# A change to a kernel

A Trainium2 kernel in raw Bass. Each change is traced through the code before it is run; then its result is given, and at the end why.

## The inputs

From the reference program:

~~~python
kernel_name = 'mk_sandwich_d1_jaxref_r4_401f01'
_drawn_inputs = setup_inputs
def setup_inputs(seed: int=0):
    np.random.seed(seed)
    _w = jnp.asarray
    def _L0_attn_setup():
        import jax, jax.numpy as jnp
        import numpy as np
        EMBED_DIM = 256
        NUM_HEADS = 16
        HEAD_DIM = EMBED_DIM // NUM_HEADS
        BATCH = 2
        SEQ = 512
        key = jax.random.key(seed)
        ks = jax.random.split(key, 9)
        f16 = jnp.float16
        def w(k):
            return (jax.random.normal(k, (EMBED_DIM, EMBED_DIM), dtype=jnp.float32) * 0.02).astype(f16)
        def b(k):
            return (jax.random.normal(k, (EMBED_DIM,), dtype=jnp.float32) * 0.02).astype(f16)
        hidden = (jax.random.normal(ks[0], (BATCH, SEQ, EMBED_DIM), dtype=jnp.float32) * 0.5).astype(f16)
        return {'hidden_states': hidden, 'wq': w(ks[1]), 'bq': b(ks[2]), 'wk': w(ks[3]), 'bk': b(ks[4]), 'wv': w(ks[5]), 'bv': b(ks[6]), 'wo': w(ks[7]), 'bo': b(ks[8])}
    _L0_attn_in = _L0_attn_setup()
    def _L0_ffn_setup():
        import jax, jax.numpy as jnp
        import numpy as np
        D, F, E, K = (256, 688, 8, 2)
        key = jax.random.key(seed)
        k0, k1, k2, k3, k4 = jax.random.split(key, 5)
        s = 0.02
        x = jax.random.normal(k0, (2, 128, D), jnp.float32)
        Ws = jax.random.normal(k1, (D, E), jnp.float32) * s
        bs = jnp.zeros((E,), jnp.float32)
        Wg = jax.random.normal(k2, (E, D, F), jnp.float32) * s
        Wu = jax.random.normal(k3, (E, D, F), jnp.float32) * s
        Wd = jax.random.normal(k4, (E, F, D), jnp.float32) * s
        return {'x': x, 'Ws': Ws, 'bs': bs, 'Wg': Wg, 'Wu': Wu, 'Wd': Wd}
    _L0_ffn_in = _L0_ffn_setup()
    _d = {'L0_attn_hidden_states': _L0_attn_in['hidden_states'], 'L0_attn_wq': _L0_attn_in['wq'], 'L0_attn_bq': _L0_attn_in['bq'], 'L0_attn_wk': _L0_attn_in['wk'], 'L0_attn_bk': _L0_attn_in['bk'], 'L0_attn_wv': _L0_attn_in['wv'], 'L0_attn_bv': _L0_attn_in['bv'], 'L0_attn_wo': _L0_attn_in['wo'], 'L0_attn_bo': _L0_attn_in['bo'], 'L0_ffn_Ws': _L0_ffn_in['Ws'], 'L0_ffn_bs': _L0_ffn_in['bs'], 'L0_ffn_Wg': _L0_ffn_in['Wg'], 'L0_ffn_Wu': _L0_ffn_in['Wu'], 'L0_ffn_Wd': _L0_ffn_in['Wd']}
    _x0 = _d['L0_attn_hidden_states']
    _d['L0_attn_hidden_states'] = jax.random.normal(jax.random.fold_in(jax.random.key(seed), 1), (8, 512, 256), dtype=_x0.dtype)
    del _x0
    return _d
def setup_inputs(seed=0):
    import zlib
    import numpy as np
    out = dict(_drawn_inputs(seed))
    spreads = {'L0_ffn_bs': (0.0, 0.1)}
    factors = {}
    for name, (base, spread) in spreads.items():
        noise = np.random.default_rng([zlib.crc32(name.encode()), seed]).standard_normal(out[name].shape)
        drawn = base * np.exp(spread * noise) if base else spread * noise
        out[name] = jnp.asarray(drawn.astype(out[name].dtype))
    for name, factor in factors.items():
        out[name] = (out[name] * factor).astype(out[name].dtype)
    return out
~~~

## The kernel

This version passes the check below. Parts that the changes do not touch are left out, as marked.

~~~python
from contextlib import ExitStack
import concourse.bass as bass
from concourse import mybir
ALU = mybir.AluOpType
ACT = mybir.ActivationFunctionType
AX = mybir.AxisListType
F32 = mybir.dt.float32
F16 = mybir.dt.float16
BF16 = mybir.dt.bfloat16
U32 = mybir.dt.uint32
P = 128
B, T, D = 8, 512, 256
H, HD = 16, 16
KD = D // P
# ... lines 15 to 17 left out
E, F = 8, 688
FC = -(-F // P)
FR = F - (FC - 1) * P
# ... lines 21 to 25 left out
def width(key_tiles):
# ... lines 27 to 31 left out
TS = 2 * P
# ... lines 33 to 38 left out
GU_UP = (FC - 1) * P
GU_LAST = 2 * GU_UP
GU = GU_LAST + P // 2 + FR
# ... lines 42 to 44 left out
WSCALE = 256.0
HSCALE = 64.0
MASK = -10000.0
INV_SCALE = float(HD) ** 0.5
def hold(eng, sem, value, spare):
    eng.wait_ge(sem, value)
    eng.sem_inc(spare, 1)
class Chain:
    def __init__(self, eng, sem, spare):
        self.eng, self.sem, self.spare, self.base, self.n = eng, sem, spare, 0, 0
    def link(self, ins):
        ins.then_inc(self.sem, 1)
        self.n += 1
        hold(self.eng, self.sem, self.base + self.n, self.spare)
    def mark(self, ins):
        ins.then_inc(self.sem, 1)
        self.n += 1
    def settle(self):
        hold(self.eng, self.sem, self.base + self.n, self.spare)
    def rebase(self, base):
        self.base, self.n = base, 0
def build(nc, x, wq, wk, wv, wo, bq, bk, bv, bo, ws, bs, wg, wu, wd, out):
# ... lines 67 to 70 left out
    with outer:
        def sb(stack, name, shape, dt):
            return stack.enter_context(nc.sbuf_tensor(name, shape, dt))
        def sem(name):
            return outer.enter_context(nc.semaphore(name))
        spare = sem("spare")
        bank = [outer.enter_context(nc.psum_tensor(f"bank{i}", [P, 512], F32)) for i in range(8)]
# ... lines 78 to 82 left out
            "rows": sb(outer, "rows", [P, QT, TOP, W // 2], F32),
            "scattered": sem("scattered"),
            "fill": sb(outer, "fill", [P, E], F32),
            "first": sb(outer, "first", [P, E], F32),
        }
        attention(nc, sb, sem, spare, bank, keep, x, wq, wk, wv, wo, bq, bk, bv, bo, ws, bs, wg, wu, wd,
                  x1_dram, xs_dram)
        experts(nc, sb, sem, spare, bank, keep, xs_dram, ys_dram)
        combine(nc, sb, sem, spare, keep, x1_dram, ys_dram, out)
# ... lines 92 to 100 left out
def attention(nc, sb, sem, spare, bank, keep, x, wq, wk, wv, wo, bq, bk, bv, bo, ws, bs, wg, wu, wd,
# ... lines 102 to 105 left out
    stack = ExitStack()
    with stack:
# ... lines 108 to 122 left out
        before = sb(stack, "before", [P, P], F16)
# ... lines 124 to 142 left out
        x1 = sb(stack, "x1", [P, QT, D], F16)
        stats = sb(stack, "stats", [P, QT, 6], F32)
        mv = sb(stack, "mv", [P, QT, 2], F16)
        veps = sb(stack, "veps", [P, QT], F16)
        std = sb(stack, "std", [P, QT], F16)
        cen = sb(stack, "cen", [P, QT, D], F16)
        rstd = sb(stack, "rstd", [P, QT], F32)
# ... lines 150 to 156 left out
        both = sb(stack, "both", [P, QT, E], F16)
# ... lines 158 to 183 left out
        var_ready = sem("var_ready")
        veps_ready = sem("veps_ready")
        std_ready = sem("std_ready")
# ... lines 187 to 244 left out
        def places(b, which, part):
            if which == 1:
                return ((keep["wd"][part][:, bass.ds(b * (FC * D), FC * D)], st_d[:, :]),)
            dst = keep["gu"][part][:, bass.ds(b * (KD * GU), KD * GU)].rearrange("p (k c) -> p k c", k=KD)
# ... lines 249 to 253 left out
        with nc.Block() as block:
            @block.sync
            def _(sp):
                def load_x(dst, b, signal):
                    sp.dma_start(dst[:, :, :], x_v[b, :, :, :]).then_inc(signal, 16)
# ... lines 259 to 261 left out
                def load_d(e):
                    sp.dma_start(st_d[:, 0:(FC - 1) * D].rearrange("p (c d) -> p c d", c=FC - 1),
                                 wd[e, 0:(FC - 1) * P, :].rearrange("(c p) d -> p c d", p=P)).then_inc(d_in, 16)
                    sp.dma_start(st_d[0:FR, (FC - 1) * D:FC * D], wd[e, (FC - 1) * P:F, :]).then_inc(d_in, 16)
                def batch(b, first, in_last, more_x):
                    hold(sp, lo_ready, 3 * b + 1, spare)
                    load_gu(wu, b, u_in)
                    if not first:
                        hold(sp, x1_ready, b, spare)
                        sp.dma_start(x1_v[b - 1, :, :, :], x1[:, :, :]).then_inc(x1_out, 16)
# ... lines 272 to 280 left out
                sp.sem_inc(x1_out, 16)
                load_x(x_sb, 0, x_in)
                for dst, src in ((wq_sb[:, :, :, :], wq), (wk_sb[:, :, :, :], wk), (wv_sb[:, :, :], wv),
# ... lines 284 to 288 left out
                    sp.dma_start(dst, src).then_inc(w_in, 16)
# ... lines 290 to 303 left out
                sp.dma_start(x1_v[B - 1, :, :, :], x1[:, :, :]).then_inc(x1_out, 16)
# ... lines 305 to 307 left out
            def _(pool):
                gp = nc.gpsimd
# ... lines 310 to 318 left out
                pool.sem_inc(ids_ready, 1)
# ... lines 320 to 343 left out
                def rsqrt(n):
                    hold(pool, var_ready, n + 1, spare)
                    gp.tensor_scalar(veps[:, :], mv[:, :, 1], LN_EPS16, None, ALU.add).then_inc(veps_ready, 1)
                    pool.wait_ge(veps_ready, n + 1)
                    gp.tensor_tensor(std[:, :], veps[:, :], power[:, 0, :], ALU.pow).then_inc(std_ready, 1)
                    pool.wait_ge(std_ready, n + 1)
                    gp.tensor_tensor(rstd[:, :], std[:, :], power[:, 1, :], ALU.pow).then_inc(rstd_ready, 1)
                def scale_stage(b, which):
                    stage, n, count = (st_gu, st_d, st_gu)[which], (KD * F, FC * D, KD * F)[which], 3 * b + which
                    pool.wait_ge(hi_ready, count + 1)
                    gp.tensor_tensor(stage[:, :], stage[:, :], wscale[:, 0:1].broadcast_to([P, n]),
                                     ALU.mult).then_inc(mul_ready, 1)
# ... lines 356 to 371 left out
                def batch(b, first, in_last, scattering):
                    for g in range(G):
                        for c in range(CUTS):
# ... lines 375 to 389 left out
                            if at == (2, 0):
                                if scattering:
                                    pool.wait_ge(keep["scattered"], 16 * TOP * QT * (b - 1))
                                    pool.sem_inc(xn2_free, 1)
# ... lines 394 to 402 left out
                pool.sem_inc(xn2_free, 1)
# ... lines 404 to 414 left out
                pool.sem_inc(xn2_free, 1)
                rsqrt(3 * B - 1)
            @block.scalar
            def _(act):
                sc = nc.scalar
                act.wait_ge(w_in, 16 * 10)
                sc.activation(bq_sb[:, :], bq16[:, :], ACT.Copy).then_inc(bias_ready, 1)
                sc.activation(bk_sb[:, :], bk16[:, :], ACT.Copy).then_inc(bias_ready, 1)
                act.wait_ge(bias_ready, 2)
                m16 = M16.rearrange("p (k t) -> p k t", k=KD)
                def take_xnT(b):
                    act.wait_ge(xnT_mm, b + 1)
                    sc.activation(xnT[:, :, :], m16, ACT.Copy).then_inc(xnT_ready, 1)
                def take_q(use, g):
                    act.wait_ge(q_mm, use + 1)
                    sc.activation(qT[:, g, :], Q_BANK[:, :], ACT.Identity, bias=bq_sb[:, g:g + 1]).then_inc(q_out, 1)
                def take_k(grp, g):
                    act.wait_ge(k_mm, grp + 1)
                    sc.activation(kT[:, g, :], K_BANK[:, :], ACT.Identity, bias=bk_sb[:, g:g + 1]).then_inc(k_out, 1)
                def take_q_max(use, g):
                    act.wait_ge(q_mm, use + 1)
                    sc.activation(qT[:, g, :], Q_BANK[:, :], ACT.Copy).then_inc(q_out, 1)
                def part(b, which):
# ... lines 438 to 442 left out
                def take_attT(b):
                    act.wait_ge(attT_mm, b + 1)
                    sc.activation(attT[:, :, :], m16, ACT.Copy).then_inc(attT_out, 1)
                def take_xn2T(b):
                    act.wait_ge(xn2T_mm, b + 1)
                    sc.activation(attT[:, :, :], m16, ACT.Copy).then_inc(xn2T_out, 1)
                def copy_rows(b):
                    act.wait_ge(xn2_ready, b + 1)
                    sc.activation(rows16[:, :, 1, 0:D], xn2, ACT.Copy).then_inc(copy_ready, 1)
                def weight(b):
                    act.wait_ge(dif_ready, b + 1)
                    sc.activation(e1[:, :], dif[:, :], ACT.Exp).then_inc(e1_ready, 1)
                def batch(b, first, in_last):
                    for g in range(G):
                        grp = G * b + g
                        for i, (j, tiles) in enumerate(FILLS):
# ... lines 459 to 461 left out
                            sc.activation(pT[:, lo:hi], ST_BANK[i % 2][:, 0:hi - lo], ACT.Exp,
                                          scale=1.0 / INV_SCALE).then_inc(p_ready, 1)
# ... lines 464 to 496 left out
            def _(dve):
# ... lines 498 to 500 left out
                v.memset(st_d[:, (FC - 1) * D:FC * D], 0.0).then_inc(zero_ready, 1)
# ... lines 502 to 511 left out
                def norm_moments(n):
# ... lines 513 to 515 left out
                    last.then_inc(var_ready, 1)
                def norm_centre(src, n):
                    dve.wait_ge(var_ready, n + 1)
# ... lines 519 to 537 left out
                def maxima(grp, g, i):
# ... lines 539 to 541 left out
                    for qt in tiles:
                        n = P * (qt + 1)
                        last = v.tensor_tensor_reduce(
                            out=unused[:, i % 2, at:at + n], in0=S_BANK[i % 2][:, at:at + n], in1=mask[:, T - n:T],
                            scale=-1.0, scalar=3.0e38, op0=ALU.add, op1=ALU.min,
# ... lines 547 to 558 left out
                def take_y(b, half):
                    dve.wait_ge(y_mm, 2 * b + half + 1)
# ... lines 561 to 568 left out
                def add_x(b):
# ... lines 570 to 572 left out
                    v.tensor_tensor(x1[:, :, :], xr_sb[:, :, :], y[:, :, :], ALU.add).then_inc(x1_ready, 1)
# ... lines 574 to 601 left out
                def route(b, at):
                    if at == 0:
                        dve.wait_ge(logit_mm, b + 1)
                        v.tensor_tensor(logit[:, :, :], LOGITS, bs_sb[:, :].unsqueeze(1).broadcast_to([P, QT, E]),
                                        ALU.add).then_inc(logit_out, 1)
# ... lines 607 to 611 left out
                    elif at == 2:
                        ch.settle()
                        v.tensor_tensor(dif[:, :], top[:, :, 1], top[:, :, 0], ALU.subtract).then_inc(dif_ready, 1)
# ... lines 615 to 630 left out
                def slots(b, at):
# ... lines 632 to 637 left out
                    elif at == 1:
                        ch.settle()
                        v.tensor_tensor(keep["fill"][:, :], keep["fill"][:, :], TOTAL, ALU.add).then_inc(rank_out, 1)
# ... lines 641 to 653 left out
                        v.tensor_copy(keep["rows"][:, :, :, :].bitcast(U32)[:, :, :, D // 2], ids[:, :, :])
                        v.tensor_copy(keep["rows"][:, :, :, D // 2 + 1], wts[:, :, :]
                                      ).then_inc(slot_ready, 1)
# ... lines 657 to 730 left out
            def _(pe):
                mm = nc.tensor.matmul
# ... lines 733 to 760 left out
                def scores_kq(g, i):
                    (j, tiles), at = FILLS[i], 0
                    for kt in tiles:
                        n = T - P * kt
                        last = mm(ST_BANK[i % 2][:, at:at + n], kT[32 * j:32 * j + 32, g, P * kt:P * (kt + 1)],
# ... lines 766 to 768 left out
                def add_maxima(g):
                    mm(Q_BANK[:, :], ident[:, :], qT[:, g, :], start=True, stop=False)
                    for t in range(QT):
                        last = mm(Q_BANK[:, P * t:P * (t + 1)], nmax[:, g % 2, t, :], ident[:, :],
                                  start=False, stop=(t == QT - 1))
                    last.then_inc(q_mm, 1)
                def values(grp, g, i):
# ... lines 776 to 778 left out
                    for kt in tiles:
                        for qt in range(kt, QT):
                            at = P_COL[kt, j] + P * (qt - kt)
                            last = mm(OUT[:, qt, j, 0:HD + 1], pT[:, at:at + P], va[:, g, kt, j, :],
                                      start=(i == 0 and qt == 0), stop=(i == NF - 1 and qt == QT - 1))
                    last.then_inc(pv_mm, 1)
                def project_out(b):
                    pe.wait_ge(attT_out, b + 1)
                    for t in range(QT):
                        for k in range(KD):
                            last = mm((Q_BANK, K_BANK)[t // 2][:, D * (t % 2):D * (t % 2 + 1)],
# ... lines 790 to 793 left out
                def logits(b):
                    pe.wait_ge(xn2T_out, b + 1)
                    for t in range(QT):
                        for s in range(3 * KD):
                            last = mm(LOGITS[:, t, :], attT[:, s // 3, P * t:P * (t + 1)], ws_part[:, s // 3, s % 3, :],
                                      start=(s == 0), stop=(s == 3 * KD - 1))
                    last.then_inc(logit_mm, 1)
                def ranks(b):
                    pe.wait_ge(both_ready, b + 1)
                    for t in range(QT):
                        for s in range(t + 1):
                            mm(RANKS[:, t, :], (before if s == t else ones)[:, :], both[:, s, :],
                               start=(s == 0), stop=(s == t))
                    for s in range(QT):
                        last = mm(TOTAL, ones[:, :], both[:, s, :], start=(s == 0), stop=(s == QT - 1))
                    last.then_inc(rank_mm, 1)
                def batch(b, first, in_last):
                    for g in range(G):
# ... lines 812 to 816 left out
                        for i in range(NF):
# ... lines 818 to 822 left out
                            if i == PV_LAG and not (first and g == 0):
# ... lines 824 to 826 left out
                            if i == 1 and g == 1 and not first:
# ... lines 828 to 831 left out
                            if i == AT_XN2_T and g == 2 and not first:
# ... lines 833 to 836 left out
                            if i == 0 and g == 3 and not first:
# ... lines 838 to 842 left out
                            if i == AT_RANKS and g == 3 and not first:
                                ranks(b - 1)
                            if i == AT_PROJECT_OUT and g == 1 and not first:
# ... lines 846 to 848 left out
                            if i == AT_MAXIMA and not (in_last and g == G - 1):
                                if g == 1 and not first:
# ... lines 851 to 858 left out
                        if not in_last:
# ... lines 860 to 864 left out
                            if g == 1 and not first:
                                pe.wait_ge(y_out, 2 * b)
                            if g == 3 and not first:
# ... lines 868 to 871 left out
                        if not in_last:
                            if g > 0:
                                pe.wait_ge(v_out, grp + 4)
                            if g == 1 and not first:
                                pe.wait_ge(attT_out, b)
                            if g == 2 and not first:
# ... lines 878 to 910 left out
                with pe.Fori(1, B - 1) as b:
                    batch(b, False, False)
                batch(B - 1, False, True)
                pe.wait_ge(att_out, G * B)
                transpose4(att, attT_mm)
                project_out(B - 1)
                pe.wait_ge(xn2_ready, B)
                transpose4(xn2, xn2T_mm)
                pe.wait_ge(y_out, 2 * B)
                logits(B - 1)
                ranks(B - 1)
# ... lines 922 to 927 stand in the diff
    M_MAX = B * T // TS
    ident, gu_part, wd_part = keep["ident"], keep["gu"], keep["wd"]
    stack = ExitStack()
    with stack:
        iota_m = sb(stack, "iota_m", [P, M_MAX], F32)
        iota_i = sb(stack, "iota_i", [P, NTILE], F32)
        one8 = sb(stack, "one8", [P, E], F32)
        pads = sb(stack, "pads", [P, E, TT, W // 2], F32)
        pad_ids = sb(stack, "pad_ids", [P, E, TT], F32)
# ... lines 937 to 941 left out
        past = sb(stack, "past", [P, NTILE, E], F32)
        pastn = sb(stack, "pastn", [P, NTILE, E], F32)
        own = sb(stack, "own", [P, NTILE], F32)
        begun = sb(stack, "begun", [P, NTILE], F32)
        rowf = sb(stack, "rowf", [P, NTILE], F32)
        ownc = sb(stack, "ownc", [P, NTILE], F32)
        table = sb(stack, "table", [P, 2, NTILE], U32)
        xin = [sb(stack, f"xin{j}", [P, TT, W // 2], F32) for j in range(2)]
        xin16 = [x[:, :, :].bitcast(F16) for x in xin]
        dest = [sb(stack, f"dest{j}", [P, TT], U32) for j in range(2)]
        share = [sb(stack, f"share{j}", [P, TT], F32) for j in range(2)]
        xT = [sb(stack, f"xT{j}", [P, KD, TS], F16) for j in range(2)]
        act_g = sb(stack, "act_g", [P, CP, 2 * TS], F32)
        hid = sb(stack, "hid", [P, CP, 2 * TS], F32)
        h1 = sb(stack, "h1", [P, CP, 2 * TS], F16)
        h2 = sb(stack, "h2", [P, CP, 2 * TS], F16)
        y_sb = [sb(stack, f"y_sb{j}", [P, TT, D], F32) for j in range(2)]
        G_BANK, U_BANK, Y_BANK = bank[0:3], bank[3:6], bank[6:8]
        XT16 = G_BANK[0][:, 0:KD * TS // 2].bitcast(F16)
# ... lines 961 to 965 left out
        xin_in = [sem(f"xin_in{j}") for j in range(2)]
        xT_mm = sem("xT_mm")
        xT_ready = sem("xT_ready")
        up_mm = sem("up_mm")
        silu_ready = sem("silu_ready")
        hid_ready = sem("hid_ready")
        h1_ready = sem("h1_ready")
        h2_ready = sem("h2_ready")
        down_mm = sem("down_mm")
# ... lines 975 to 986 stand in the diff
            @block.sync
            def _(sp):
                def load(h, j):
                    row = sp.value_load(table[0:1, 0, bass.ds(2 * h + j, 1)], min_val=0, max_val=ROWS - TS)
                    sp.dma_start(xin[j][:, :, :], rows_of(xs_dram, row)).then_inc(xin_in[j], 16)
                sp.wait_ge(pad_ready, 1)
                for e in range(E):
                    row = sp.value_load(fill_u[0:1, e:e + 1], min_val=0, max_val=ROWS - TS)
                    sp.dma_start(xs_dram[bass.ds(row, TS), :].rearrange("(p t) w -> p (t w)", p=P),
# ... lines 996 to 1001 left out
                def reload(h, j):
                    hold(sp, xT_mm, 2 * h + j + 1, spare)
                    hold(sp, taken, 2 * h + j + 1, spare)
                    load(h + 1, j)
                with sp.Fori(0, (NTILE - 2) // 2) as h:
                    for j in range(2):
                        reload(h, j)
                for i in range((NTILE - 2) // 2 * 2, NTILE - 2):
                    reload(i // 2, i % 2)
            @block.gpsimd
            def _(pool):
                gp = nc.gpsimd
                any_f = dict(allow_small_or_imprecise_dtypes=True)
                gp.iota(iota_m[:, :], [[TS, M_MAX]], base=0, channel_multiplier=0, **any_f).then_inc(consts, 1)
                gp.iota(iota_i[:, :], [[1, NTILE]], base=0, channel_multiplier=0, **any_f).then_inc(consts, 1)
                gp.memset(one8[:, :], 1.0).then_inc(consts, 1)
                gp.iota(pad_ids[:, :, :], [[TS, E], [1, TT]], base=TOP * B * T, channel_multiplier=TT, **any_f
                        ).then_inc(consts, 1)
                scatter_rows(gp, keep, xs_dram, 0, 1)
                def store(h, j):
                    hold(pool, y_ready, 2 * h + j + 2, spare)
                    for t in range(TT):
                        gp.indirect_dma_start(
                            out=ys_dram[:, :], in_=y_sb[j][:, t, :], in_offset=None,
                            out_offset=bass.IndirectOffsetOnAxis(ap=dest[j][:, t:t + 1], axis=0),
                        ).then_inc(ys_out[j], 16)
                with pool.Fori(0, PAIRS) as h:
                    for j in range(2):
                        store(h, j)
                for h, j in TAIL:
                    store(h, j)
                for j in range(2):
                    pool.wait_ge(ys_out[j], 16 * TT * ((NTILE - j + 1) // 2))
            @block.scalar
            def _(act):
                sc = nc.scalar
                def take_xT(i, j):
                    act.wait_ge(xT_mm, i + 1)
# ... lines 1040 to 1056 stand in the diff
                with act.Fori(0, PAIRS) as h:
                    for j in range(2):
                        tile(2 * h + j, j, False)
                for h, j in TAIL:
                    tile(2 * h + j, j, 2 * h + j == NTILE - 1)
            @block.vector
            def _(dve):
                v = nc.vector
                dve.sem_inc(y_ready, 1)
                ch = Chain(dve, plan, spare)
                v.tensor_copy(fill_u[:, :], keep["fill"][:, :])
                ch.link(v.memset(pads[:, :, :, :], 0.0))
                dve.wait_ge(consts, 4)
                v.tensor_copy(pads[:, :, :, :].bitcast(U32)[:, :, :, D // 2], pad_ids[:, :, :]).then_inc(pad_ready, 1)
                ch.link(v.tensor_tensor(count[:, :], keep["fill"][:, :], keep["first"][:, :], ALU.subtract))
                ch.link(v.tensor_tensor(over[:, :, :], count[:, :].unsqueeze(2).broadcast_to([P, E, M_MAX]),
                                        iota_m[:, :].unsqueeze(1).broadcast_to([P, E, M_MAX]), ALU.is_gt))
                ch.link(v.reduce_sum(tiles[:, :], over[:, :, :], AX.X))
                ch.link(v.tensor_tensor_scan(cum[:, :], one8[:, :], tiles[:, :], 0.0, ALU.mult, ALU.add))
                ch.link(v.tensor_tensor(past[:, :, :], iota_i[:, :].unsqueeze(2).broadcast_to([P, NTILE, E]),
                                        cum[:, :].unsqueeze(1).broadcast_to([P, NTILE, E]), ALU.is_ge))
                v.tensor_tensor(pastn[:, :, :], past[:, :, :], tiles[:, :].unsqueeze(1).broadcast_to([P, NTILE, E]),
                                ALU.mult)
                ch.link(v.reduce_sum(own[:, :], past[:, :, :], AX.X))
                ch.link(v.reduce_sum(begun[:, :], pastn[:, :, :], AX.X))
                ch.link(v.tensor_tensor(rowf[:, :], iota_i[:, :], begun[:, :], ALU.subtract))
                ch.link(v.tensor_scalar(rowf[:, :], rowf[:, :], float(TS), None, ALU.mult))
                ch.link(v.scalar_tensor_tensor(rowf[:, :], own[:, :], float(REGION), rowf[:, :], ALU.mult, ALU.add))
                ch.link(v.tensor_scalar(ownc[:, :], own[:, :], float(E - 1), None, ALU.min))
                v.tensor_copy(table[:, 0, :], rowf[:, :])
                v.tensor_copy(table[:, 1, :], ownc[:, :]).then_inc(table_ready, 1)
                def tile(h, j, first):
                    i = 2 * h + j
                    dve.wait_ge(xin_in[j], 16 * h + 16)
                    if not first:
# ... lines 1092 to 1108 stand in the diff
                        last = v.tensor_scalar(y_sb[j][:, t, :], Y_BANK[t][:, 0:D], share[j][:, t:t + 1],
                                               1.0 / (WSCALE * HSCALE), ALU.mult, ALU.mult)
                    last.then_inc(y_ready, 1)
                for j in range(2):
                    tile(0, j, True)
                with dve.Fori(1, PAIRS) as h:
                    for j in range(2):
                        tile(h, j, False)
                for h, j in TAIL:
                    tile(h, j, False)
            @block.tensor
            def _(pe):
                mm = nc.tensor.matmul
                def transpose_rows(h, j):
                    pe.wait_ge(xin_in[j], 16 * h + 16)
                    for k in range(KD):
                        for t in range(TT):
                            last = nc.tensor.transpose(XT16[:, TS * k + P * t:TS * k + P * (t + 1)],
# ... lines 1127 to 1134 stand in the diff
                            sources = ((G_BANK[c], GU_LAST, GU - GU_LAST),)
                        for dst, at, width in sources:
                            for s in range(2 * KD):
                                k, part = s // 2, s % 2
                                last = mm(dst[0:width, cols], gu_part[part][:, bass.ds(col + (k * GU + at), width)],
                                          xT[j][:, k, :], start=(s == 0), stop=(s == 2 * KD - 1))
                    last.then_inc(up_mm, 1)
# ... lines 1142 to 1178 stand in the diff
    x1_v = x1_dram.rearrange("(i t p) d -> i p t d", t=TT, p=P)
    ys_v = ys_dram[0:TOP * B * T, :].rearrange("(i t p r) d -> i p t (r d)", t=TT, p=P, r=TOP)
    out_v = out.rearrange("b (h t p) d -> (b h) p t d", t=TT, p=P)
    stack = ExitStack()
# ... lines 1183 to 1194 stand in the diff
        x1_in = [sem(f"x1_in{j}") for j in range(2)]
        sum_ready = sem("sum_ready")
        eps_ready = sem("eps_ready")
# ... lines 1198 to 1203 stand in the diff
            @block.sync
            def _(sp):
                def load(h, j):
                    sp.dma_start(ys[j][:, :, :], ys_v[2 * h + j, :, :, :]).then_inc(ys_in[j], 16)
# ... lines 1208 to 1214 stand in the diff
                for j in range(2):
                    load(0, j)
                    load_x1(0, j)
                with sp.Fori(0, N // 2 - 1) as h:
                    for j in range(2):
                        hold(sp, sum_ready, 2 * h + j + 1, spare)
                        load(h + 1, j)
                        store(h, j)
                        load_x1(h + 1, j)
                for j in range(2):
                    store(N // 2 - 1, j)
                for j in range(2):
                    sp.wait_ge(stored[j], 8 * N + 16)
            @block.gpsimd
# ... lines 1229 to 1269 stand in the diff
    import concourse.bacc as bacc
    from concourse.bass_utils import run_bass_kernel_spmd
    a = {k: np.ascontiguousarray(v) for k, v in inputs.items()}
    def by_head(w):
        w = w.T.reshape(KD, P, G, J, HD)
        r = np.zeros((KD, P, G, J, 32), w.dtype)
        r[..., :HD] = w
        return np.ascontiguousarray(r.reshape(KD, P, G, P).transpose(1, 0, 2, 3))
    def bias_by_head(b, fill):
        r = np.zeros((G, J, 32), b.dtype)
# ... lines 1280 to 1300 left out
~~~

## The check

Each version is built for the chip and then run in the instruction-level simulator with its race detector on. The run must end, and the outputs must be finite and agree with the reference within bounds. A version can fail by a data race, a semaphore race, a deadlock, NaN or inf, wrong values, a read of memory that it has not written, or a refusal by the build. The simulator fills memory that was never written with NaN and refuses most reads of bytes that still belong to an earlier tile.

## Change 1, to the kernel above

~~~diff
--- before.py
+++ after.py
@@ -922,6 +922,7 @@
 def experts(nc, sb, sem, spare, bank, keep, xs_dram, ys_dram):
     NTILE = TILES
     PAIRS = (NTILE - 1) // 2
+    UNROLL = 4
     TAIL = [(i // 2, i % 2) for i in range(2 * PAIRS, NTILE)]
     TT = TS // P
     CP = FC // 2
@@ -975,12 +976,15 @@
         y_ready = sem("y_ready")
         taken = sem("taken")
         ys_out = [sem(f"ys_out{j}") for j in range(2)]
-        def blocks(c):
-            if 2 * (c + 1) * P <= F:
-                return ((slice(0, P), slice(0, 2 * TS), G_BANK[c][:, :], U_BANK[c][:, :]),)
-            g_last = G_BANK[c][:, TS:2 * TS]
-            return ((slice(0, P), slice(0, TS), G_BANK[c][:, 0:TS], U_BANK[c][:, 0:TS]),
-                    (slice(0, FR), slice(TS, 2 * TS), g_last[0:FR, :], g_last[P // 2:P // 2 + FR, :]))
+        def block_of(n):
+            if n < CP - 1:
+                return slice(0, P), n, slice(0, 2 * TS), G_BANK[n][:, :], U_BANK[n][:, :]
+            c = CP - 1
+            if n == c:
+                return slice(0, P), c, slice(0, TS), G_BANK[c][:, 0:TS], U_BANK[c][:, 0:TS]
+            both = G_BANK[c][:, TS:2 * TS]
+            return slice(0, FR), c, slice(TS, 2 * TS), both[0:FR, :], both[P // 2:P // 2 + FR, :]
+        NB = CP + 1
         def rows_of(dram, row):
             return dram[bass.ds(row, TS), :].rearrange("(t p) d -> p t d", p=P)
         with nc.Block() as block:
@@ -1040,17 +1044,23 @@
                     sc.activation(xT[j][:, :, :], XT16.rearrange("p (k t) -> p k t", k=KD), ACT.Copy
                                   ).then_inc(xT_ready, 1)
                 def tile(i, j, is_last):
-                    for c in range(CP):
-                        act.wait_ge(up_mm, CP * i + c + 1)
-                        for rows, cols, gate, _ in blocks(c):
-                            last = sc.activation(act_g[rows, c, cols], gate, ACT.Silu,
-                                                 scale=1.0 / WSCALE)
-                        last.then_inc(silu_ready, 1)
-                        act.wait_ge(hid_ready, CP * i + c + 1)
+                    def silu(n):
+                        rows, c, cols, gate, _ = block_of(n)
+                        act.wait_ge(up_mm, NB * i + n + 1)
+                        sc.activation(act_g[rows, c, cols], gate, ACT.Silu, scale=1.0 / WSCALE
+                                      ).then_inc(silu_ready, 1)
+                    def high(n):
+                        rows, c, cols, _, _ = block_of(n)
+                        act.wait_ge(hid_ready, NB * i + n + 1)
                         act.wait_ge(down_mm, i + 1)
-                        for rows, cols, _, _ in blocks(c):
-                            last = sc.activation(h1[rows, c, cols], hid[rows, c, cols], ACT.Copy)
-                        last.then_inc(h1_ready, 1)
+                        sc.activation(h1[rows, c, cols], hid[rows, c, cols], ACT.Copy).then_inc(h1_ready, 1)
+                    for n in range(NB - 2):
+                        silu(n)
+                        high(n)
+                    silu(NB - 2)
+                    silu(NB - 1)
+                    high(NB - 2)
+                    high(NB - 1)
                     if not is_last:
                         take_xT(i + 1, 1 - j)
                 take_xT(0, 0)
@@ -1092,17 +1102,23 @@
                         dve.wait_ge(ys_out[j], 16 * TT * h)
                     v.tensor_copy(dest[j][:, :], xin[j][:, :, :].bitcast(U32)[:, :, D // 2])
                     v.tensor_copy(share[j][:, :], xin[j][:, :, D // 2 + 1]).then_inc(taken, 1)
-                    for c in range(CP):
-                        dve.wait_ge(silu_ready, CP * i + c + 1)
-                        for rows, cols, _, other in blocks(c):
-                            last = v.scalar_tensor_tensor(hid[rows, c, cols], other, HSCALE / WSCALE,
-                                                          act_g[rows, c, cols], ALU.mult, ALU.mult)
-                        last.then_inc(hid_ready, 1)
-                        dve.wait_ge(h1_ready, CP * i + c + 1)
-                        for rows, cols, _, _ in blocks(c):
-                            last = v.tensor_tensor(h2[rows, c, cols], hid[rows, c, cols], h1[rows, c, cols],
-                                                   ALU.subtract)
-                        last.then_inc(h2_ready, 1)
+                    def hidden(n):
+                        rows, c, cols, _, other = block_of(n)
+                        dve.wait_ge(silu_ready, NB * i + n + 1)
+                        v.scalar_tensor_tensor(hid[rows, c, cols], other, HSCALE / WSCALE, act_g[rows, c, cols],
+                                               ALU.mult, ALU.mult).then_inc(hid_ready, 1)
+                    def low(n):
+                        rows, c, cols, _, _ = block_of(n)
+                        dve.wait_ge(h1_ready, NB * i + n + 1)
+                        v.tensor_tensor(h2[rows, c, cols], hid[rows, c, cols], h1[rows, c, cols], ALU.subtract
+                                        ).then_inc(h2_ready, 1)
+                    for n in range(NB - 2):
+                        hidden(n)
+                        low(n)
+                    hidden(NB - 2)
+                    hidden(NB - 1)
+                    low(NB - 2)
+                    low(NB - 1)
                     dve.wait_ge(down_mm, i + 2)
                     dve.wait_ge(taken, i + 1)
                     for t in range(TT):
@@ -1127,8 +1143,11 @@
                                                        xin16[j][:, t, P * k:P * (k + 1)], ident[:, :])
                     last.then_inc(xT_mm, 1)
                 def up(i, j, c, col):
+                    last = None
                     for half in range(2):
                         n, cols = 2 * c + half, slice(TS * half, TS * (half + 1))
+                        if half and c == CP - 1:
+                            last.then_inc(up_mm, 1)
                         if n < FC - 1:
                             sources = ((G_BANK[c], n * P, P), (U_BANK[c], GU_UP + n * P, P))
                         else:
@@ -1142,37 +1161,44 @@
                 def down(i, col):
                     for c in range(FC):
                         rows = P if c < FC - 1 else FR
-                        if c % 2 == 0:
-                            pe.wait_ge(h1_ready, CP * i + c // 2 + 1)
+                        block, is_new = (c // 2, c % 2 == 0) if c < FC - 1 else (NB - 1, True)
+                        if is_new:
+                            pe.wait_ge(h1_ready, NB * i + block + 1)
                         for s, (h, w) in enumerate(((h1, 0), (h1, 1), (h2, 0))):
-                            if c % 2 == 0 and s == 2:
-                                pe.wait_ge(h2_ready, CP * i + c // 2 + 1)
+                            if is_new and s == 2:
+                                pe.wait_ge(h2_ready, NB * i + block + 1)
                             for t in range(TT):
                                 at = (c % 2) * TS + t * P
                                 last = mm(Y_BANK[t][:, 0:D], h[0:rows, c // 2, at:at + P],
                                           wd_part[w][0:rows, bass.ds(col + c * D, D)],
                                           start=(c == 0 and s == 0), stop=(c == FC - 1 and s == 2))
                     last.then_inc(down_mm, 1)
-                def tile(h, j, is_last):
+                def expert_of(i):
+                    return pe.value_load(table[0:1, 1, bass.ds(i, 1)], min_val=0, max_val=E - 1)
+                def tile(h, j, is_last, expert):
                     i = 2 * h + j
-                    expert = pe.value_load(table[0:1, 1, bass.ds(i, 1)], min_val=0, max_val=E - 1)
                     col_gu, col_d = expert * (KD * GU), expert * (FC * D)
                     pe.wait_ge(xT_ready, i + 1)
                     for c in range(CP):
                         up(i, j, c, col_gu)
                     if not is_last:
-                        pe.wait_ge(silu_ready, CP * i + 1)
+                        pe.wait_ge(silu_ready, NB * i + 1)
                         transpose_rows(h + j, 1 - j)
                     pe.wait_ge(y_ready, i + 1)
+                    following = None if is_last else expert_of(i + 1)
                     down(i, col_d)
+                    return following
                 pe.sem_inc(down_mm, 1)
                 pe.wait_ge(table_ready, 1)
                 transpose_rows(0, 0)
-                with pe.Fori(0, PAIRS) as h:
-                    for j in range(2):
-                        tile(h, j, False)
-                for h, j in TAIL:
-                    tile(h, j, 2 * h + j == NTILE - 1)
+                LOOPS = (NTILE - 1) // UNROLL
+                with pe.Fori(0, LOOPS) as h:
+                    expert = expert_of(UNROLL * h)
+                    for n in range(UNROLL):
+                        expert = tile(UNROLL // 2 * h + n // 2, n % 2, False, expert)
+                expert = expert_of(UNROLL * LOOPS)
+                for i in range(UNROLL * LOOPS, NTILE):
+                    expert = tile(i // 2, i % 2, i == NTILE - 1, expert)
 def combine(nc, sb, sem, spare, keep, x1_dram, ys_dram, out):
     TT = 2
     N = NT // TT
@@ -1183,12 +1209,12 @@
     with stack:
         ys = [sb(stack, f"ys{j}", [P, TT, TOP * D], F32) for j in range(2)]
         x1 = [sb(stack, f"x1c{j}", [P, TT, D], F16) for j in range(2)]
-        total = sb(stack, "total", [P, TT, D], F32)
+        total = [sb(stack, f"total{j}", [P, TT, D], F32) for j in range(2)]
         res = [sb(stack, f"res{j}", [P, TT, D], F32) for j in range(2)]
-        nrm = sb(stack, "nrm", [P, TT, D], F32)
-        stats = sb(stack, "stats3", [P, TT, 6], F32)
-        mv = sb(stack, "mv3", [P, TT, 2], F32)
-        std = sb(stack, "std3", [P, TT], F32)
+        nrm = [sb(stack, f"nrm{j}", [P, TT, D], F32) for j in range(2)]
+        stats = [sb(stack, f"stats3_{j}", [P, TT, 6], F32) for j in range(2)]
+        mv = [sb(stack, f"mv3_{j}", [P, TT, 2], F32) for j in range(2)]
+        std = [sb(stack, f"std3_{j}", [P, TT], F32) for j in range(2)]
         rstd = sb(stack, "rstd3", [P, TT], F32)
         eps = sb(stack, "eps", [P, 1], F32)
         ys_in = [sem(f"ys_in{j}") for j in range(2)]
@@ -1198,6 +1224,7 @@
         cchain = sem("cchain")
         var_ready = sem("var_ready3")
         std_ready = sem("std_ready3")
+        nrm_ready = sem("nrm_ready")
         fin = sem("fin")
         stored = [sem(f"stored{j}") for j in range(2)]
         with nc.Block() as block:
@@ -1208,7 +1235,7 @@
                 def load_x1(h, j):
                     sp.dma_start(x1[j][:, :, :], x1_v[2 * h + j, :, :, :]).then_inc(x1_in[j], 16)
                 def store(h, j):
-                    hold(sp, fin, 2 * h + j + 1, spare)
+                    hold(sp, fin, 2 * h + j + 3, spare)
                     sp.dma_start(out_v[2 * h + j, :, :, :], res[j][:, :, :]).then_inc(stored[j], 16)
                 for j in range(2):
                     sp.sem_inc(stored[j], 16)
@@ -1229,41 +1256,61 @@
             def _(pool):
                 gp = nc.gpsimd
                 gp.memset(eps[:, :], LN_EPS).then_inc(eps_ready, 1)
+                pool.sem_inc(fin, 2)
+                with pool.Fori(0, N // 2) as h:
+                    for j in range(2):
+                        n = 2 * h + j
+                        pool.wait_ge(x1_in[j], 16 * h + 16)
+                        pool.wait_ge(stored[j], 16 * h + 16)
+                        pool.wait_ge(nrm_ready, n + 1)
+                        gp.tensor_tensor(res[j][:, :, :], nrm[j][:, :, :], x1[j][:, :, :], ALU.add).then_inc(fin, 1)
             @block.scalar
             def _(act):
                 act.wait_ge(eps_ready, 1)
-                with act.Fori(0, N) as i:
-                    act.wait_ge(var_ready, i + 1)
-                    nc.scalar.activation(std[:, :], mv[:, :, 1], ACT.Sqrt, bias=eps[:, 0:1]).then_inc(std_ready, 1)
+                with act.Fori(0, N // 2) as h:
+                    for j in range(2):
+                        act.wait_ge(var_ready, 2 * h + j + 1)
+                        nc.scalar.activation(std[j][:, :], mv[j][:, :, 1], ACT.Sqrt, bias=eps[:, 0:1]
+                                             ).then_inc(std_ready, 1)
             @block.vector
             def _(dve):
                 v = nc.vector
                 ch = Chain(dve, cchain, spare)
-                with dve.Fori(0, N // 2) as h:
-                    for j in range(2):
-                        n = 2 * h + j
-                        ch.rebase(4 * n)
-                        dve.wait_ge(ys_in[j], 16 * (h + 1))
-                        v.tensor_tensor(total[:, :, :], ys[j][:, :, 0:D], ys[j][:, :, D:2 * D], ALU.add
+                def step(h, j, first=False, last=False):
+                    n = 2 * h + j
+                    ch.rebase(2 * n)
+                    if first:
+                        ch.n = 1
+                    if not last:
+                        dve.wait_ge(ys_in[j], 16 * h + 16)
+                        v.tensor_tensor(total[j][:, :, :], ys[j][:, :, 0:D], ys[j][:, :, D:2 * D], ALU.add
                                         ).then_inc(sum_ready, 1)
+                    if not first:
+                        dve.wait_ge(std_ready, n)
+                        ch.mark(v.reciprocal(rstd[:, :], std[1 - j][:, :]))
+                    if not last:
                         dve.wait_ge(sum_ready, n + 1)
                         for t in range(TT):
-                            last = v.bn_stats(stats[:, t, :], total[:, t, :])
-                        ch.link(last)
+                            done = v.bn_stats(stats[j][:, t, :], total[j][:, t, :])
+                        ch.mark(done)
+                    ch.settle()
+                    if not last:
                         for t in range(TT):
-                            last = v.bn_aggr(mv[:, t, :], stats[:, t, :])
-                        last.then_inc(var_ready, 1)
-                        dve.wait_ge(var_ready, n + 1)
-                        dve.wait_ge(std_ready, n + 1)
-                        ch.link(v.reciprocal(rstd[:, :], std[:, :]))
+                            done = v.bn_aggr(mv[j][:, t, :], stats[j][:, t, :])
+                        done.then_inc(var_ready, 1)
+                    if not first:
+                        dve.wait_ge(fin, n)
                         for t in range(TT):
-                            last = v.tensor_scalar(nrm[:, t, :], total[:, t, :], mv[:, t, 0:1], rstd[:, t:t + 1],
-                                                   ALU.subtract, ALU.mult)
-                        ch.link(last)
-                        dve.wait_ge(x1_in[j], 16 * h + 16)
-                        dve.wait_ge(stored[j], 16 * h + 16)
-                        ch.link(v.tensor_tensor(res[j][:, :, :], nrm[:, :, :], x1[j][:, :, :], ALU.add))
-                        dve.sem_inc(fin, 1)
+                            done = v.tensor_scalar(nrm[1 - j][:, t, :], total[1 - j][:, t, :], mv[1 - j][:, t, 0:1],
+                                                   rstd[:, t:t + 1], ALU.subtract, ALU.mult)
+                        done.then_inc(nrm_ready, 1)
+                dve.sem_inc(cchain, 1)
+                step(0, 0, first=True)
+                step(0, 1)
+                with dve.Fori(1, N // 2) as h:
+                    for j in range(2):
+                        step(h, j)
+                step(N // 2, 0, last=True)
 _OUT = ("out_0", (B, T, D), "float32")
 def kernel(**inputs):
     import numpy as np
~~~

### Trace

1. The hunks in order.
- `experts` head: adds `UNROLL = 4`.
- `blocks(c)` becomes `block_of(n)` with `NB = CP + 1`; touches `G_BANK`, `U_BANK`.
- ScalarE `tile`: `silu`/`high` per block; `up_mm`, `silu_ready`, `hid_ready`, `h1_ready` now count NB per tile.
- VectorE `tile`: `hidden`/`low` per block, same counts, plus `h2_ready`.
- `up`: one extra `up_mm` increment between the halves of `c == CP - 1`.
- `down` and TensorE `tile`: new waits, `expert_of`, a loop unrolled by 4.
- `combine`: `total`, `nrm`, `stats`, `mv`, `std` doubled; `rstd` stays single.
- New semaphore `nrm_ready`; `store` waits on `fin` at +3.
- The residual add moves to GpSimd; ScalarE loops by pairs; VectorE becomes a skewed `step`.

2. Constants. F = 688, so FC = 6, FR = 688 − 640 = 48, CP = 3, NB = 4, TS = 256. `G_BANK` is banks 0–2, `U_BANK` banks 3–5. The blocks are:
- n = 0, 1: whole banks `G_BANK[n]`, `U_BANK[n]`.
- n = 2: gate `G_BANK[2][:, 0:256]`, other `U_BANK[2][:, 0:256]`.
- n = 3: gate `G_BANK[2][0:48, 256:512]`, other `G_BANK[2][64:112, 256:512]`.

3. Counts of `up_mm`. In tile i, `up` increments once for c = 0, once for c = 1, and twice for c = 2, which makes 4 = NB. For c = 2 the `last` of half 0 is the final matmul into `U_BANK[2]`; it takes value 4i+3. `last` is then reassigned in half 1 and takes 4i+4, so no instruction carries two increments. `silu(n)` waits for 4i+n+1, which matches: tile 0 waits for 1, 2, 3, 4 and tile 5 for 21 to 24.

4. Does the new increment let a reader into a bank that TensorE is still writing? For c = 2, half 0 writes `G_BANK[2][0:128, 0:256]` and `U_BANK[2][0:128, 0:256]`, then signals 4i+3. With no wait between, half 1 (n = 5 = FC − 1) runs `sources = ((G_BANK[c], GU_LAST, GU - GU_LAST),)`. The width is P // 2 + FR = 112, so four matmuls write `G_BANK[2][0:112, 256:512]`, which covers all four quadrants of bank 2.
`silu(2)` waits only on `act.wait_ge(up_mm, NB * i + n + 1)`, which is 4i+3, and reads `G_BANK[2][:, 0:256]` on all partitions. No semaphore orders that read against the half-1 writes. Before the change the one increment followed both halves, so the read came after all writes to bank 2.
The columns are disjoint, but the Trainium skill, page "PSUM — Partial Sum Buffer", states that two engines on one bank and quadrant collide even at different addresses, and that PSUM must be guarded by bank and quadrant. ScalarE may in practice reach `silu(2)` late, after `high(1)`, but `high(1)` waits on `hid_ready` and `down_mm` at i+1, and neither follows half 1 of this tile. The pair is unordered from tile 0 on: a bank conflict between TensorE and ScalarE.

5. Do ScalarE and VectorE meet in bank 2? `hidden(2)` reads `U_BANK[2]`, which is bank 5, while `silu(3)` reads bank 2; these differ. `hidden(3)` reads bank 2 after `silu_ready` reaches 4i+4, which follows both ScalarE reads. `hidden(2)` reads bank 5 after its writes end, and half 1 does not write bank 5. This pair is closed.

6. Can the reordered tails block each other? ScalarE runs silu(2), silu(3), high(2), high(3); VectorE runs hidden(2), hidden(3), low(2), low(3). `hidden(2)` needs silu(2), `high(2)` needs hidden(2), `low(2)` needs high(2). Every wait is met by an earlier step of the other engine, so there is no cycle.

7. Waits in `down`. c = 0, 2, 4 wait for blocks 0, 1, 2 and c = 5 waits for block 3. c = 4 reads columns 0:256 of slot 2, written by block 2. c = 5 reads rows 0:48, columns 256:512, written by block 3. The final `h2_ready` wait at 4i+4 follows `hidden(3)`, so the next tile's `up` overwrites banks 0–5 after all the `silu` and `hidden` reads of them. `pe.wait_ge(silu_ready, NB * i + 1)` guards `XT16` in bank 0 against `silu(0)`.

8. The unrolled TensorE loop. With `tile(2h + n // 2, n % 2, …)` the index is i = 4h + n. `expert_of(UNROLL * h)` is reloaded at each trip and again before the tail, so no value crosses the back edge. The loop ends at i = 4·LOOPS − 1 ≤ NTILE − 2, so `expert_of(i + 1)` stays inside `table`. The value of `TILES` is left out. The extra load in the last unrolled tile is unused. Whether the registers suffice at this unroll, the Trainium skill does not say.

9. The `cchain` count in `combine`. It starts at 1.
- Step 0: base 0, `ch.n = 1`, one mark gives 2, and `settle` waits for 2.
- Step 1: base 2, two marks, wait for 4.
- Step n: wait for 2n+2.
- Last step n = N: one mark, wait for 2N+1, which is the value reached.
`settle` orders the reciprocal before `tensor_scalar` and `bn_stats` before `bn_aggr`.

10. The skewed buffers. Step n reads `std[1 - j]` after `std_ready` ≥ n, the Sqrt of row n−1. That Sqrt waited for `var_ready` at n, so `mv[1 - j]` is complete before `tensor_scalar` reads it. The Sqrt of row n+1 rewrites the same `std` after `var_ready` at n+2, which comes after the settled reciprocal of step n. `total[1 - j]` and `rstd` are rewritten in step n+1 after the reads of step n with only VectorE order between them; this same-engine write after read is a possible second fault, met later than step 4.

11. The `fin` count. It starts at 2, and GpSimd's add for row m brings it to m+3, which matches `store`. Step n writes `nrm` of row n−1, last read by the add for row n−3, complete at value n: `dve.wait_ge(fin, n)` closes it. Row m's `nrm_ready` increment is the (m+1)-th, matching GpSimd's wait. `load_x1(h + 1, j)` is issued after the `hold` on `fin` in `store`, so `x1[j]` is free. `res[j]` is guarded by `stored[j]`. All GpSimd operands are in SBUF.

12. Is there a cycle through the sync queue? For row n it holds on `sum_ready` n+1, loads `ys` of row n+2, then holds for the add of row n. That add needs step n+1, which needs `ys` of row n+1, issued one turn earlier. The chain advances.

13. Weighing. Counts agree and no deadlock appears. The access in step 4 is unordered on every schedule: ScalarE reads bank 2 on `up_mm` at 4i+3 while TensorE may still be writing the other half of that bank. It lies in `experts`, ahead of anything in `combine`. The remaining doubt is whether the detector flags disjoint columns of one bank. The forecast is a data race in the form of a PSUM bank conflict.

Verdict before the run: it fails with a data race (chance of passing: 14 in 100).

### Result

The version failed with a data race.

~~~text
PsumBankConflict: PSUM bank conflict (core 0): Activation READ(bank2) and the earlier PE WRITE(bank2) both use PSUM bank 2, partitions 0-31, and nothing orders them: the earlier instruction is PE instruction #3456 and engine Activation is only synchronized with PE instructions through #3452.
Prior Instruction I-5645 :  PE Matmult out=[dt.float32@bank2_set+256:[[512, 112], [1, 256]]] in=[dt.float16@xT0_set+256:[[512, 128], [1, 256]], dt.float16@gu_part1_set:R[PE_tmp_5643][[22272, 128], [1, 112]]] start_tensor_calc=False stop_tensor_calc=True tile_size=(128, 128) tile_position=(0, 0)  update:S[up_mm]++1
Current Instruction I-5113 : ACT Activation wait:S[up_mm]>=R[Activation_tmp_5110] out=[dt.float32@act_g_set+1024:[[1536, 128], [1, 256]]] in=[dt.float32@bank2_set:[[512, 128], [1, 256]], 0, 0.00390625, 0] func=ActivationFunctionType.Silu  update:S[silu_ready]++1
~~~

## Trying a fix

Step 4 found this fault: `silu(2)` is the Activation that reads `G_BANK[2][:, 0:256]`, synchronized only through PE #3452, while half 1's matmul #3456 writes columns 256:512 of bank 2. A repair must make `silu(NB - 2)` wait for tile i's last `up_mm` increment.

~~~diff
--- before.py
+++ after.py
@@ -1047,5 +1047,5 @@
                     def silu(n):
                         rows, c, cols, gate, _ = block_of(n)
-                        act.wait_ge(up_mm, NB * i + n + 1)
+                        act.wait_ge(up_mm, NB * i + (NB if n == NB - 2 else n + 1))
                         sc.activation(act_g[rows, c, cols], gate, ACT.Silu, scale=1.0 / WSCALE
                                       ).then_inc(silu_ready, 1)
~~~

With the patch `silu(2)` waits for 4i+4, so both halves of bank 2 are written before ScalarE reads it. Half 1 waits on no semaphore after half 0, so no cycle arises, and every count stays as it was. The main remaining risk is in `combine`, which the first fault may have hidden: `total`, `mv` and `rstd` are rewritten after reads by `tensor_scalar` with only VectorE queue order between. An in-order engine should make that harmless. Chance of passing: 82 in 100.

The patched version failed with a data race.

~~~text
RaceCondition: Single-core race (core 0)
WRITE(total0) without proper synchronization with prior op READ(total0) which is DVE instruction #2507, but this WRITE is only synchronized with DVE instructions through #2504.
Prior Instruction I-7979 : DVE TensorScalarPtr wait:S[fin]>=1 out=[dt.float32@nrm0_set:[[512, 128], [1, 256]]] in=[dt.float32@total0_set:[[512, 128], [1, 256]], dt.float32@mv3_0_set:[[4, 128], [1, 1]], dt.float32@rstd3_set:[[2, 128], [1, 1]]] op0=AluOpType.subtract reverse0=False op1=AluOpType.mult reverse1=False apply_transpose=False is_tensor_scalar_addr=False is_scalar_tensor_tensor=False is_tensor_tensor_scan=False negate_second_output=False 
[cut]
~~~

### A second try, on top of the first

The bank fault is gone, and a fault it hid now shows, the one step 11... of the trace lists in step 10. In `step(0, 1)` (n = 1) the `tensor_scalar` that waits for `fin` at 1 is DVE #2507 and reads `total[0]`. Step n = 2 opens with the add that writes `total[0]`, and its only wait is on `ys_in[0]`; DVE is synchronized only through #2504. Queue order does not satisfy the check. The skewed `step` dropped the old `ch.link(last)` after that `tensor_scalar`. The next reciprocal into `rstd` and `bn_aggr` into `mv` have the same gap. One wait after `nrm_ready` covers all three: step n raises it to n. The message is cut after the reading instruction.

~~~diff
--- before.py
+++ after.py
@@ -1305,4 +1305,5 @@
                                                    rstd[:, t:t + 1], ALU.subtract, ALU.mult)
                         done.then_inc(nrm_ready, 1)
+                        hold(dve, nrm_ready, n, spare)
                 dve.sem_inc(cchain, 1)
                 step(0, 0, first=True)
~~~

Steps 1 to n each raise `nrm_ready` once, so the hold for n is met by the instruction just issued and cannot deadlock. It completes both reads of `total`, `mv` and `rstd` before the next step rewrites them. `stats` is covered through `std_ready`, `nrm` through `fin`. Step 0 does not reach the line, so no count is off. A remaining risk is an unordered pair on `fin`, or in the values after it. Chance of passing: 88 in 100.

The patched version passed the check.

The pass confirms that no race is left in the check, bank conflict included; it was not run on a chip. The hold orders each `tensor_scalar` before the next step's rewrites, so it cures the second fault. It could equally stand before the next step's first instruction, which in the last step is the reciprocal. The first try's wait holds `silu(2)` until both halves are written, as before the change, and leaves the 4i+3 increment releasing nothing.

Four wordings need correction. The first try's "A repair must make" is too strong: TensorE could instead wait before half 1 until `silu(2)` has read bank 2. The phrase "the one step 11..." should name step 10 alone. The first try's "should make that harmless" did not hold in the check. For `mv` there is no "same gap": `ch.settle()` before `bn_aggr` waits for that step's `bn_stats`, issued after the earlier `tensor_scalar`.

## Why change 1 failed

The rule for the first fault comes from the Trainium skill, page "PSUM — Partial Sum Buffer": two engines may not use one bank and quadrant at once, even at disjoint columns. Before the change, the single `up_mm` increment for `c == CP - 1` followed both halves and kept the read behind all writes to bank 2.

The runs showed a second fault in `combine`. For the check, VectorE queue order alone does not order a write after an earlier VectorE read of the same bytes: the read has to be known complete through a wait or an explicit drain. Before the change, `ch.link(last)` after `tensor_scalar` supplied that for `total` and `rstd`. The skewed `step` signalled only `nrm_ready`, on which VectorE did not wait.

By that page a chip is harmed when two engines overlap in one bank and quadrant: a collision error and mostly wrong read data; whether they overlap in time here is not run. What a chip makes of the second pair is not run either.

The trace in hindsight. Steps 4 and 10 decided it. Step 4 holds: the missing order on bank 2 is what the first message reports. The result settles the doubt of step 13: disjoint columns of one bank are flagged. The possible second fault of step 10 is real for the check: once the bank fault was mended, the rewrite of `total` failed by itself. The rewrite of `rstd` has no message of its own, and the one hold orders it too. The patched version's pass also shows that the build accepts the unroll, which step 8 left open and which rests on the left-out `TILES`.

To carry over. When a TensorE completion signal is moved earlier or split, list the PSUM banks that the matmuls after it still write, and check that no access of another engine released by it touches the same bank and quadrant, even at other columns, unless something else orders the two. When a loop is skewed and a wait is dropped, check every buffer that the next step rewrites for a completed last read, on the same engine too.
